# A change to a kernel

A Trainium2 kernel in raw Bass. Each change is traced through the code before it is run; then its result is given, and at the end why.

## The inputs

From the reference program:

~~~python
kernel_name = 'mk_adaln_attn_ffn_d1_seqx_r8_682e4a'
~~~

The reference program's inputs, by name, type and shape:

~~~text
x: float32 [4, 256, 256]
fside_BxSxS_0: float32 [4, 256, 256]
cond_512: float32 [4, 64]
L0_cond_w: float32 [256]
L0_cond_u: float32 [256]
L0_attn_w_qkv: float32 [768, 256]
L0_attn_b_qkv: float32 [768]
L0_attn_w_out: float32 [256, 256]
L0_attn_b_out: float32 [256]
L0_cond2_w: float32 [256]
L0_cond2_u: float32 [256]
L0_ffn_W_up: float32 [1024, 256]
L0_ffn_W_gate: float32 [1024, 256]
L0_ffn_W_down: float32 [256, 1024]
~~~

## The kernel

This version passes the check below. Parts that the changes do not touch are left out, as marked.

~~~python
from contextlib import ExitStack
import concourse.bass as bass
from concourse import mybir
from concourse.alu_op_type import AluOpType as ALU
ACT = mybir.ActivationFunctionType
AX = mybir.AxisListType
F32 = mybir.dt.float32
F16 = mybir.dt.float16
BF16 = mybir.dt.bfloat16
P = 128
B, T, C = 4, 256, 256
TD = 64
H, HD = 16, 16
E = 1024
CT = C // P
QT = T // P
ET = E // P
EG = 2
NG = ET // EG
CW = CT * T
HP = H // 2
NJ = HP // CT
NT = 6
RING = 3
HI_ACT = (0, 2, 3, 5)
LO_POOL = (1, 3)
SOFTMAX_SCALE = HD ** -0.5
CLAMP = 30.0
DEN_MIN = 1e-8
QUANT_EPS = 1e-8
X_SCALE = 16.0
ROUND = 1.5 * 2 ** 23
MASKED = -1e30
STACK = 64
ROW_MAX = STACK - 1
HALF_ONES = 0x3C003C00
V_W, V_U, V_BQ, V_BK, V_BO, V_COLS = 0, 4, 8, 10, 12, 14
def build(nc, x_d, k_d, cond_d, vec_d, bv_d, wqkv_d, wo_d, wup_d, wgate_d, wdown_d, out_d):
    with ExitStack() as ctx:
        def sb(name, shape, dt=F32):
            return ctx.enter_context(nc.sbuf_tensor(name, shape, dt))
        def sem(name):
            return ctx.enter_context(nc.semaphore(name))
# ... lines 44 to 52 left out
        identity = sb("identity", [P, P])
# ... lines 54 to 75 left out
        wkv2 = sb("wkv2", [P, B, CW])
        halves = sb("halves", [P, 2, 2, CT, T], F16)
        stack = sb("stack", [P, 2, HP, T], F16)
        v_sb = sb("v_sb", [P, QT, H, HD])
        v_hi = sb("v_hi", [P, QT, H, HD + 1], F16)
        v_lo = sb("v_lo", [P, QT, H, HD], F16)
        row_max = sb("row_max", [P, QT, H])
        neg_max = sb("neg_max", [H, T], F16)
        probs = sb("probs", [P, RING, 2 * 512])
        probs_hi = sb("probs_hi", [P, NT, 2 * 512], F16)
        probs_lo = sb("probs_lo", [P, NT, 2 * 512], F16)
        row_rec = sb("row_rec", [P, QT, H])
        heads = sb("heads", [P, QT, H, HD])
        heads_t = sb("heads_t", [P, CT, T])
        sig_x1 = sb("sig_x1", [P, CW])
        x2_hi = sb("x2_hi", [P, CT, T], F16)
# ... lines 92 to 102 left out
        wide = [ctx.enter_context(nc.psum_tensor(f"wide{i}", [P, 2, 512], F32)) for i in range(2)]
        attn_ps = ctx.enter_context(nc.psum_tensor("attn_ps", [P, QT, 512], F32))
        acc_ps = ctx.enter_context(nc.psum_tensor("acc_ps", [P, CT, T], F32))
        turn_ps = ctx.enter_context(nc.psum_tensor("turn_ps", [P, CT, T], F32))
        k_in0, k_in, x_in0, x_in, small_in, bv_in, wqkv_in, wo_in = (
            sem(n) for n in ("k_in0", "k_in", "x_in0", "x_in", "small_in", "bv_in", "wqkv_in", "wo_in"))
        w_in = [sem(f"w_in{i}") for i in range(3)]
        blank, zeros_q, ident_made, masks_made, v_ones = (
            sem(n) for n in ("blank", "zeros_q", "ident_made", "masks_made", "v_ones"))
        tsum_done, tf_done, half_done, expw_done, decayw_done, decay_done, gain_done, sigx_done = (
            sem(n) for n in ("tsum_done", "tf_done", "half_done", "expw_done", "decayw_done",
                             "decay_done", "gain_done", "sigx_done"))
# ... lines 115 to 124 left out
        recn_done = [sem(f"recn_done{c}") for c in range(2)]
        numsig_done, wkv1_done, wkv2_done = (sem(n) for n in ("numsig_done", "wkv1_done", "wkv2_done"))
        qk_done, hi_done, lo_done = ([sem(f"{n}_{side}") for side in "qk"] for n in ("proj_done", "hi_done", "lo_done"))
        v_proj_done, v_done, stack_free, stack_in, max_row_in = (
            sem(n) for n in ("v_proj_done", "v_done", "stack_free", "stack_in", "max_row_in"))
        score_done, max_done, max_turned, neg_done, score_t_done, prob_done, av_done = (
            sem(n) for n in ("score_done", "max_done", "max_turned", "neg_done", "score_t_done",
                             "prob_done", "av_done"))
        vsum_done, vhi_done, probhi_dve, problo_dve, problo_pool, expt_done, tfsum_done = (
            sem(n) for n in ("vsum_done", "vhi_done", "probhi_dve", "problo_dve", "problo_pool",
                             "expt_done", "tfsum_done"))
        rowrec_done, heads_done, heads_turned, heads_t_done, proj_done, x1_done = (
            sem(n) for n in ("rowrec_done", "heads_done", "heads_turned", "heads_t_done",
                             "proj_done", "x1_done"))
        sigx1_done, x2_done, x2hi_done, x2lo_done = (
            sem(n) for n in ("sigx1_done", "x2_done", "x2hi_done", "x2lo_done"))
        abs_done, abs_total, scale_done, inv_done, scaled_done, round_done, tern_done = (
# ... lines 142 to 145 left out
        ug_done, hid_done, hidhi_done, hidlo_done, down_done, y_done, y_out_in = (
            sem(n) for n in ("ug_done", "hid_done", "hidhi_done", "hidlo_done",
                             "down_done", "y_done", "y_out_in"))
        HI_DVE = tuple(j for j in range(NT) if j not in HI_ACT)
        LO_DVE = tuple(j for j in range(NT) if j not in LO_POOL)
        def upto(tiles, b, j):
            return len(tiles) * b + tiles.index(j) + 1
        def after_first(b):
            return not isinstance(b, int) or b > 0
        def high_ready(engine, b, j):
            if j in HI_ACT:
                engine.wait_ge(prob_done, NT * b + j + 1)
            else:
                engine.wait_ge(probhi_dve, upto(HI_DVE, b, j))
        def low_ready(engine, b, j):
            if j in LO_POOL:
                engine.wait_ge(problo_pool, upto(LO_POOL, b, j))
            else:
                engine.wait_ge(problo_dve, upto(LO_DVE, b, j))
        SPREAD = ((0, 0), (1, 0), (0, 1))
        def flat(ap):
            return ap.rearrange("p a b -> p (a b)")
        block = ctx.enter_context(nc.Block())
        @block.sync
        def _(sp):
            sp.dma_start(k_t[:, 0], k_d[:, 0]).then_inc(k_in0, 16)
            sp.dma_start(vec[:, :], vec_d).then_inc(small_in, 16)
            sp.dma_start(cond_b[:, :, :], cond_d.partition_broadcast(P)).then_inc(small_in, 16)
            sp.dma_start(x_t[:, 0], x_d[:, 0]).then_inc(x_in0, 16)
            sp.dma_start(wqkv[:, :, :], wqkv_d).then_inc(wqkv_in, 16)
            sp.dma_start(bv_b[:, :], bv_d.partition_broadcast(P)).then_inc(bv_in, 16)
            sp.dma_start(k_t[:, 1:B], k_d[:, 1:B]).then_inc(k_in, 16)
            sp.dma_start(x_t[:, 1:B], x_d[:, 1:B]).then_inc(x_in, 16)
            for i, w_d in enumerate((wup_d, wgate_d, wdown_d)):
                sp.dma_start(w_raw[i][:, :], w_d).then_inc(w_in[i], 16)
            sp.dma_start(wo[:, :, :], wo_d).then_inc(wo_in, 16)
            sp.wait_ge(zeros_q, 1)
            with sp.Fori(1, B + 1) as batch:
                sp.wait_ge(stack_free, batch)
                for side in (1, 0):
                    sp.wait_ge(hi_done[side], batch)
                    for r, parts in enumerate(SPREAD):
                        if parts[side] == 0:
                            sp.dma_start(stack[r::4, side, :, :], halves[:, side, 0, :, :]).then_inc(stack_in, 16)
                for side in (1, 0):
                    sp.wait_ge(lo_done[side], batch)
                    for r, parts in enumerate(SPREAD):
                        if parts[side] == 1:
                            sp.dma_start(stack[r::4, side, :, :], halves[:, side, 1, :, :]).then_inc(stack_in, 16)
                sp.wait_ge(neg_done, batch)
                sp.dma_start(stack[ROW_MAX::STACK, 0, :, :], neg_max[:, :]).then_inc(max_row_in, 16)
            for b in range(B):
                sp.wait_ge(y_done, b + 1)
                sp.dma_start(out_d[:, b], x_t[:, b]).then_inc(y_out_in, 16)
            sp.wait_ge(y_out_in, 16 * B)
        @block.gpsimd
        def _(pool):
            def scan_input(b):
                nc.gpsimd.tensor_tensor(ek[:, 0, :], ek[:, 1, :], flat(k_t[:, b]), ALU.mult).then_inc(ekv_done, 1)
            def low_values(b):
                pool.wait_ge(vhi_done, b + 1)
                nc.gpsimd.tensor_tensor(v_lo[:, :, :, :], v_sb[:, :, :, :], v_hi[:, :, :, 0:HD],
                                        ALU.subtract).then_inc(v_done, 1)
            def differences(b, c):
                e = extra[:, c]
                nc.gpsimd.tensor_tensor(e[:, 1, :], e[:, 1, :], ek[:, 1, :], ALU.subtract).then_inc(dif_done, 1)
            def extra_products(b, c):
                e = extra[:, c]
                pool.wait_ge(dif_done, 2 * b + c + 1)
                nc.gpsimd.tensor_tensor(e[:, 0, :], e[:, 1, :], flat(k_t[:, b]), ALU.mult).then_inc(extra_done, 1)
            def add_extra(c, b):
                pool.wait_ge(extra_done, 2 * b + 1 + c)
                pool.wait_ge(fwd_done[c], 4 * b + 4)
                nc.gpsimd.tensor_tensor(fwd[c][:, :, :], fwd[c][:, :, :], extra[:, c],
                                        ALU.add).then_inc(fwd_extra[c], 1)
            def sums(c, b):
                pool.wait_ge(fwd_extra[c], b + 1)
                pool.wait_ge(bwd_done[c], 4 * b + 4)
                nc.gpsimd.tensor_tensor(bwd[c][:, :, :], bwd[c][:, :, :], fwd[c][:, :, :],
                                        ALU.add).then_inc(sum_done[c], 1)
            def gate_first(b):
                pool.wait_ge(sigx_done, min(b, 1) + 1)
                pool.wait_ge(sum_done[0], b + 1)
                nc.gpsimd.tensor_tensor(bwd[0][:, 0, :], bwd[0][:, 0, :], sig_x[:, b],
                                        ALU.mult).then_inc(numsig_done, 1)
            def low_hidden(b, g):
                pool.wait_ge(hidhi_done, NG * b + g + 1)
                nc.gpsimd.tensor_tensor(hid_lo[:, g % 2], hid[:, g % 2], hid_hi[:, g % 2],
                                        ALU.subtract).then_inc(hidlo_done, 1)
            def low_probs(b, j):
                high_ready(pool, b, j)
                nc.gpsimd.tensor_tensor(probs_lo[:, j, :], probs[:, j % RING, :], probs_hi[:, j, :],
                                        ALU.subtract).then_inc(problo_pool, 1)
            nc.gpsimd.memset(identity[:, :], 0.0).then_inc(blank, 1)
            nc.gpsimd.memset(mask_qk[:, :], 0.0).then_inc(blank, 1)
            nc.gpsimd.memset(mask_kq[:, :], 0.0).then_inc(blank, 1)
            nc.gpsimd.memset(ones[:, :], 1.0).then_inc(ident_made, 1)
            nc.gpsimd.memset(stack[:, 0].bitcast(mybir.dt.uint32), 0).then_inc(zeros_q, 1)
            nc.gpsimd.memset(stack[:, 1].bitcast(mybir.dt.uint32), HALF_ONES).then_inc(stack_free, 1)
            nc.gpsimd.memset(v_hi[:, :, :, HD:HD + 1], 1.0).then_inc(v_ones, 1)
            pool.wait_ge(ex_exp, 1)
            differences(0, 0)
            extra_products(0, 0)
# ... lines 249 to 262 left out
            for b in range(B):
# ... lines 264 to 274 left out
                if more:
                    differences(b + 1, 1)
                    extra_products(b + 1, 1)
                low_values(b)
                if b:
                    for g in range(NG):
                        low_hidden(b - 1, g)
                if not b:
                    gate_first(b + 1)
                for j in LO_POOL:
                    low_probs(b, j)
                if more:
                    add_extra(1, b + 1)
                    sums(1, b + 1)
        @block.scalar
        def _(act):
            def exp_wkv(b, first=False):
                act.wait_ge(z_done, 5 if first else 10)
                if not first:
                    act.wait_ge(bwd_done[1], 4 * b)
                    act.wait_ge(fwd_extra[1], b)
                nc.scalar.activation(ek[:, 1, :], flat(z_k[:, 0 if first else b - 1]), ACT.Exp)
                nc.scalar.activation(extra[:, :, 1, :], z_u[:, 0 if first else b - 1].rearrange("p w c t -> p w (c t)"),
                                     ACT.Exp).then_inc(ex_exp, 1)
            def first_reciprocal(c, b):
                act.wait_ge(den_done[c], b + 1)
                nc.scalar.activation(rec[c][:, :], bwd[c][:, 1, :], ACT.Ln).then_inc(log_done[c], 1)
                act.wait_ge(log_done[c], b + 1)
                nc.scalar.activation(rec[c][:, :], rec[c][:, :], ACT.Exp, scale=-1.0).then_inc(rec_done[c], 1)
# ... lines 304 to 312 left out
            def silu_up(b, e):
                act.wait_ge(ug_done, ET * b + e + 1)
                nc.scalar.activation(silu[:, e % 2], attn_ps[:, e % 2, 0:T], ACT.Silu,
                                     scale=up_scale[:, 0:1]).then_inc(silu_done, 1)
# ... lines 317 to 321 left out
            def minus_maxima(b):
                act.wait_ge(max_turned, b + 1)
                nc.scalar.activation(neg_max[:, :], turn_ps[0:H, 0, :], ACT.Copy, scale=-1.0).then_inc(neg_done, 1)
            def exp_probs(b, j):
                act.wait_ge(score_t_done, NT * b + j + 1)
                if j in HI_ACT:
                    nc.scalar.activation(probs_hi[:, j, :], flat(wide[j % 2][:, :, :]), ACT.Exp, scale=SOFTMAX_SCALE)
                if j >= RING:
                    low_ready(act, b, j - RING)
                nc.scalar.activation(probs[:, j % RING, :], flat(wide[j % 2][:, :, :]), ACT.Exp,
                                     scale=SOFTMAX_SCALE).then_inc(prob_done, 1)
            def turned_heads(b):
                act.wait_ge(heads_turned, b + 1)
                nc.scalar.activation(heads_t[:, :, :], turn_ps[:, :, :], ACT.Copy).then_inc(heads_t_done, 1)
            def sigmoid_x1(b):
                act.wait_ge(x1_done, 2 * b + 2)
                nc.scalar.activation(sig_x1[:, :], flat(x_t[:, b]), ACT.Exp, scale=-1.0).then_inc(negx1_exp, 1)
                act.wait_ge(negx1_exp, b + 1)
                nc.scalar.activation(sig_x1[:, :], sig_x1[:, :], ACT.Ln, bias=1.0).then_inc(x1_log, 1)
                act.wait_ge(x1_log, b + 1)
                nc.scalar.activation(sig_x1[:, :], sig_x1[:, :], ACT.Exp, scale=-1.0).then_inc(sigx1_done, 1)
# ... lines 343 to 350 left out
            def log_and_exp():
                nc.scalar.preload_act_table_set("natural_log_exp_and_others")
# ... lines 353 to 370 left out
            def scale_weights(i):
                act.wait_ge(inv_done, 1)
                nc.scalar.activation(w_raw[i][:, :], w_raw[i][:, :], ACT.Copy,
                                     scale=w_inv[:, i:i + 1], bias=ROUND).then_inc(scaled_done, 1)
            def step(b, ffn=True, more=True):
                if ffn:
                    if more:
                        exp_wkv(b + 1)
                    turned_heads(b - 1)
                    first_reciprocal(1, b)
                    sigmoid_x1(b - 1)
                    if more:
                        first_reciprocal(0, b + 1)
                    nc.scalar.preload_act_table(ACT.Silu)
                    for e in range(3):
                        silu_up(b - 1, e)
                    high_hidden(b - 1, 0)
                minus_maxima(b)
                if ffn:
                    for e in range(3, ET):
                        silu_up(b - 1, e)
                        if e % EG == 0:
                            high_hidden(b - 1, e // EG - 1)
                    high_hidden(b - 1, NG - 1)
                    log_and_exp()
                for j in range(NT):
                    if not ffn and j == 0:
                        scale_weights(0)
                        scale_weights(1)
                    if not ffn and j == 2:
                        scale_weights(2)
                    exp_probs(b, j)
                    if not ffn and j == 0:
                        first_reciprocal(0, b + 1)
                    if more and j == (3 if ffn else 5):
                        high_halves(b + 1, 1)
                if more:
                    high_halves(b + 1, 0)
# ... lines 409 to 413 left out
            with act.Fori(1, B - 1) as b:
                step(b)
            step(B - 1, more=False)
            turned_heads(B - 1)
            sigmoid_x1(B - 1)
            nc.scalar.preload_act_table(ACT.Silu)
            for e in range(ET):
                silu_up(B - 1, e)
        @block.vector
        def _(dve):
# ... lines 424 to 434 left out
            def exponents(lo, hi):
                nc.vector.tensor_scalar(z_k[:, 0:hi - lo], k_t[:, lo:hi], CLAMP, None, ALU.min).then_inc(z_done, 1)
                for c in range(2):
                    for ct in range(CT):
                        u = vec[:, V_U + 2 * c + ct:V_U + 2 * c + ct + 1]
                        nc.vector.tensor_scalar(z_u[:, 0:hi - lo, c, ct, :], k_t[:, lo:hi, ct, :],
                                                u, CLAMP, ALU.add, ALU.min).then_inc(z_done, 1)
            def scan_input(b):
                dve.wait_ge(ex_exp, b + 1)
                nc.vector.tensor_tensor(ek[:, 0, :], ek[:, 1, :], flat(k_t[:, b]), ALU.mult).then_inc(ekv_done, 1)
            def scans(c, b, backward, parts=(1, 0)):
                dve.wait_ge(ex_exp, b + 1)
                if c == 1 and backward and after_first(b):
                    dve.wait_ge(wkv2_done, b)
                for half in parts:
                    if half == 0:
                        dve.wait_ge(ekv_done, b + 1)
                    for ct in range(CT):
                        scan(c, b, half, ct, backward)
            def sums(c, b):
                dve.wait_ge(fwd_extra[c], b + 1)
                dve.wait_ge(bwd_done[c], 4 * b + 4)
                nc.vector.tensor_tensor(bwd[c][:, :, :], bwd[c][:, :, :], fwd[c][:, :, :],
                                        ALU.add).then_inc(sum_done[c], 1)
            def bound_denominator(c, b):
                dve.wait_ge(sum_done[c], b + 1)
                nc.vector.tensor_scalar(bwd[c][:, 1, :], bwd[c][:, 1, :], DEN_MIN, None,
                                        ALU.max).then_inc(den_done[c], 1)
# ... lines 463 to 480 left out
            def low_halves(b, side):
# ... lines 482 to 485 left out
                for ct in range(CT):
                    lo = nc.vector.scalar_tensor_tensor(
                        halves[:, side, 1, ct, :], bank[:, ct, :], vec[:, bias + ct:bias + ct + 1],
                        halves[:, side, 0, ct, :], ALU.add, ALU.subtract)
                lo.then_inc(lo_done[side], 1)
            def values(b):
                dve.wait_ge(v_proj_done, b + 1)
                bias = bv_b[:, :].rearrange("p (h d) -> p h d", h=H)
                for kt in range(QT):
                    src = wide[1][:, 0, kt * C:(kt + 1) * C].rearrange("p (h d) -> p h d", h=H)
                    nc.vector.tensor_tensor(v_sb[:, kt], src, bias, ALU.add).then_inc(vsum_done, 1)
                dve.wait_ge(vsum_done, 2 * b + 2)
                if after_first(b):
                    dve.wait_ge(av_done, b)
                    dve.wait_ge(v_done, b)
                nc.vector.tensor_copy(v_hi[:, :, :, 0:HD], v_sb[:, :, :, :]).then_inc(vhi_done, 1)
            def maxima(b, j):
                if j == 0 and after_first(b):
                    dve.wait_ge(max_turned, b)
                dve.wait_ge(score_done, NT * b + j + 1)
                if j < 2:
                    qt, pair0, per = 0, 4 * j, 4
                else:
                    qt, pair0, per = 1, 2 * (j - 2), 2
                out = row_max[:, qt, :].rearrange("p (a q) -> p a q", a=2)[:, :, pair0:pair0 + per]
                src = wide[j % 2][:, :, :].rearrange("p a (q k) -> p a q k", q=per)
                nc.vector.tensor_reduce(out, src, AX.X, ALU.max).then_inc(max_done, 1)
            def high_probs(b, j):
                dve.wait_ge(prob_done, NT * b + j + 1)
                nc.vector.tensor_copy(probs_hi[:, j, :], probs[:, j % RING, :]).then_inc(probhi_dve, 1)
            def low_probs(b, j):
                high_ready(dve, b, j)
                nc.vector.tensor_tensor(probs_lo[:, j, :], probs[:, j % RING, :], probs_hi[:, j, :],
                                        ALU.subtract).then_inc(problo_dve, 1)
            def normalize(b):
                dve.wait_ge(av_done, b + 1)
                got = attn_ps[:, :, 0:H * (HD + 1)].rearrange("p q (h e) -> p q h e", h=H)
                nc.vector.reciprocal(row_rec[:, :, :], got[:, :, :, HD]).then_inc(rowrec_done, 1)
                dve.wait_ge(rowrec_done, b + 1)
                nc.vector.tensor_tensor(heads[:, :, :, :], got[:, :, :, 0:HD],
                                        row_rec[:, :, :].unsqueeze(3).broadcast_to([P, QT, H, HD]),
                                        ALU.mult).then_inc(heads_done, 1)
            def residual(b):
                dve.wait_ge(proj_done, b + 1)
                for ct in range(CT):
                    nc.vector.scalar_tensor_tensor(x_t[:, b, ct, :], acc_ps[:, ct, :],
                                                   vec[:, V_BO + ct:V_BO + ct + 1], x_t[:, b, ct, :],
                                                   ALU.add, ALU.add).then_inc(x1_done, 1)
# ... lines 534 to 587 left out
            dve.wait_ge(x_in0, 16)
            dve.wait_ge(ex_exp, 1)
            exponents(1, B)
            values(0)
            for j in range(NT):
                maxima(0, j)
            dve.wait_ge(abs_total, 1)
# ... lines 595 to 605 left out
            def round_weights(i):
                dve.wait_ge(scaled_done, i + 1)
                nc.vector.tensor_scalar(w_tern[i][:, :], w_raw[i][:, :], -ROUND, 1.0,
                                        ALU.add, ALU.min).then_inc(round_done, 1)
                dve.wait_ge(round_done, i + 1)
                nc.vector.tensor_scalar(w_tern[i][:, :], w_tern[i][:, :], -1.0, None, ALU.max).then_inc(tern_done, 1)
            def step(b, ffn=True, more=True):
                if ffn:
                    normalize(b - 1)
                    values(b)
                    bound_denominator(1, b)
                if more:
                    scans(0, b + 1, False)
                    scans(0, b + 1, True)
                if ffn:
                    residual(b - 1)
                    maxima(b, 0)
                    maxima(b, 1)
                    if more:
                        bound_denominator(0, b + 1)
                    ffn_input(b - 1)
                    maxima(b, 2)
                    maxima(b, 3)
                    gate(b - 1, 0)
                    maxima(b, 4)
                    gate(b - 1, 1)
                    maxima(b, 5)
                    gate(b - 1, 2)
                    for stage in range(3):
                        if more:
                            divide(0, b + 1, (stage,))
                        gate(b - 1, stage + 3)
                    divide(1, b, (0, 1))
                    gate(b - 1, 6)
                    gate(b - 1, 7)
                    divide(1, b, (2,))
                else:
                    divide(1, b)
                    sums(0, b + 1)
                    bound_denominator(0, b + 1)
                for j in range(NT):
                    if j in HI_DVE:
                        high_probs(b, j)
                    if j in LO_DVE:
                        low_probs(b, j)
                    if not ffn and j in (0, 2, 3):
                        round_weights(max(j - 1, 0))
                    if j == 0 and ffn:
                        finish(b - 1)
                    if j == 1 and not ffn:
                        divide(0, b + 1)
                    if j == 1 and more:
                        scans(1, b + 1, False)
                    if j == 2 and more:
                        scans(1, b + 1, True)
                    if j == 4 and more and ffn:
                        low_halves(b + 1, 1)
                if not ffn:
                    low_halves(b + 1, 1)
                if more:
                    low_halves(b + 1, 0)
# ... lines 667 to 686 left out
        def _(pe):
# ... lines 688 to 702 left out
            def values(b):
                if after_first(b):
                    pe.wait_ge(prob_done, NT * b)
                for kt in range(QT):
                    for dt in range(CT):
                        mm = nc.tensor.matmul(wide[1][:, 0, kt * C:(kt + 1) * C], wkv1[:, dt, kt * P:(kt + 1) * P],
                                              wqkv[:, dt, 2 * C:3 * C], start=(kt == 0 and dt == 0),
                                              stop=(dt == CT - 1), skip_group_check=True)
                mm.then_inc(v_proj_done, 1)
            def keep_busy(n, bank=attn_ps[:, 1, :]):
                for _ in range(n):
                    nc.tensor.matmul(bank, identity_b[:, :],
                                     mask_kq[:, :].unsqueeze(1).broadcast_to([P, 4, P]), start=True, stop=True)
# ... lines 716 to 743 left out
            def rows(side, a, pair, n, lo, hi):
                return stack[STACK * a:STACK * a + n, side, pair, lo:hi]
            def scores(b, j):
                if j == 0:
                    pe.wait_ge(stack_in, 32 * len(SPREAD) * (b + 1))
                if j == 1:
                    pe.wait_ge(vsum_done, 2 * (b + 1))
                if j >= 2:
                    pe.wait_ge(max_done, NT * b + j - 1)
                pair0, per, width = (4 * j, 4, P) if j < 2 else (2 * (j - 2), 2, T)
                q0 = 0 if j < 2 else P
                tile = wide[j % 2][:, :, :].rearrange("p a (q k) -> p a q k", q=per)
                for a in range(2):
                    nc.tensor.matmul(tile[:, a, :, width - P:width], identity_b[:, :],
                                     mask_qk[:, :].unsqueeze(1).broadcast_to([P, per, P]),
                                     start=True, stop=False, skip_group_check=True)
                for i in range(per):
                    for a in range(2):
                        mm = nc.tensor.matmul(tile[:, a, i, :], rows(0, a, pair0 + i, ROW_MAX, q0, q0 + P),
                                              rows(1, a, pair0 + i, ROW_MAX, 0, width),
                                              start=False, stop=True, skip_group_check=True)
                mm.then_inc(score_done, 1)
# ... lines 766 to 771 left out
            def score_t(b, j):
# ... lines 773 to 782 left out
                for i in range(per):
                    for a in range(2):
                        mm = nc.tensor.matmul(tile[:, a, i, :],
                                              rows(1, a, pair0 + i, STACK, k0, k0 + P),
                                              rows(0, a, pair0 + i, STACK, T - width, T),
                                              start=False, stop=True, skip_group_check=True)
                mm.then_inc(score_t_done, 1)
            def weigh(b, j):
                if j == 0:
                    pe.wait_ge(v_done, b + 1)
                    if after_first(b):
                        pe.wait_ge(hid_done, ET * b)
                high_ready(pe, b, j)
                low_ready(pe, b, j)
                pair0, per = (2 * j, 2) if j < 4 else (4 * (j - 4), 4)
                kt = 0 if j < 4 else 1
                hi, lo = (t[:, j, :].rearrange("p (a s q) -> p a s q", a=2, s=per)
                          for t in (probs_hi, probs_lo))
                for i in range(2 * per):
                    h = 2 * pair0 + i
                    for qt in ((0, 1) if j < 4 else (1,)):
                        q0 = qt * P if j < 4 else 0
                        at = h * (HD + 1)
                        for p, v, n in ((hi, v_hi, HD + 1), (hi, v_lo, HD), (lo, v_hi, HD + 1)):
                            mm = nc.tensor.matmul(attn_ps[:, qt, at:at + n], p[:, i % 2, i // 2, q0:q0 + P],
                                                  v[:, kt, h, :], start=(j == 0 and h == 0 and p is hi and v is v_hi),
                                                  stop=(p is lo and (qt == 0 or j >= 4)), skip_group_check=True)
                if j == NT - 4:
                    mm.then_inc(stack_free, 1)
                if j == NT - 1:
                    mm.then_inc(av_done, 1)
            def turn_heads(b):
                pe.wait_ge(heads_done, b + 1)
                pe.wait_ge(neg_done, b + 1)
                for qt in range(QT):
                    for ct in range(CT):
                        src = heads[:, qt, ct * 8:(ct + 1) * 8, :].rearrange("p h d -> p (h d)")
                        mm = nc.tensor.transpose(turn_ps[:, ct, qt * P:(qt + 1) * P], src, identity[:, :])
                mm.then_inc(heads_turned, 1)
            def project(b):
                pe.wait_ge(heads_t_done, b + 1)
                for et in range(CT):
                    for dt in range(CT):
                        mm = nc.tensor.matmul(acc_ps[:, et, :], wo[:, dt, et * P:(et + 1) * P], heads_t[:, dt, :],
                                              start=(et == 0 and dt == 0), stop=(dt == CT - 1),
                                              skip_group_check=True)
                mm.then_inc(proj_done, 1)
# ... lines 830 to 843 left out
            keep_busy(0)
            pe.wait_ge(abs_done, 3)
            nc.tensor.matmul(acc_ps[:, 0, 0:3], ones[:, :], abs_sum[:, :], start=True, stop=True).then_inc(abs_total, 1)
            pe.wait_ge(v_ones, 1)
            def step(b, ffn=True, more=True):
                if ffn:
                    turn_heads(b - 1)
                    keep_busy(4)
                    project(b - 1)
                    for j in range(4):
                        scores(b, j)
                    keep_busy(3)
                    up_gate(b - 1, 0)
                    scores(b, 4)
                    up_gate(b - 1, 1)
                    scores(b, 5)
                    up_gate(b - 1, 2)
                    turn_maxima(b)
                    for e in range(3, ET):
                        up_gate(b - 1, e)
                        if e in (5, 7):
                            down(b - 1, e // EG - 2)
                score_t(b, 0)
                score_t(b, 1)
                if ffn:
                    down(b - 1, 2)
                    down(b - 1, 3)
                score_t(b, 2)
                if more and ffn:
                    queries_or_keys(b + 1, 1)
                score_t(b, 3)
                weigh(b, 0)
                score_t(b, 4)
                weigh(b, 1)
                score_t(b, 5)
                if not ffn:
                    queries_or_keys(b + 1, 1)
                if more:
                    queries_or_keys(b + 1, 0)
                weigh(b, 2)
                weigh(b, 3)
                weigh(b, 4)
                weigh(b, 5)
                if more:
                    values(b + 1)
# ... lines 889 to 891 left out
            with pe.Fori(1, B - 1) as b:
                step(b)
            step(B - 1, more=False)
            keep_busy(5, wide[1][:, 1, :])
            turn_heads(B - 1)
            keep_busy(4)
            project(B - 1)
            keep_busy(12)
            for e in range(ET):
# ... lines 901 to 905 left out
def kernel(x, fside_BxSxS_0, cond_512, L0_cond_w, L0_cond_u, L0_attn_w_qkv, L0_attn_b_qkv, L0_attn_w_out,
# ... lines 907 to 910 left out
    def tiles_first(a):
        a = np.asarray(a)
        return np.ascontiguousarray(a.reshape(a.shape[0] // P, P, -1).transpose(1, 0, 2))
    def tokens(a):
        return np.ascontiguousarray(np.asarray(a).reshape(B, T, CT, P).transpose(3, 0, 2, 1))
    ct, a, i, j = np.meshgrid(np.arange(CT), np.arange(2), np.arange(HD), np.arange(NJ), indexing="ij")
    order = ((2 * CT * j + 2 * ct + a) * HD + i).reshape(-1)
    order = np.concatenate([order, C + order, 2 * C + np.arange(C)])
    bias = np.asarray(L0_attn_b_qkv)[order].reshape(3, C)
    vectors = np.stack([np.asarray(v) for v in (L0_cond_w, L0_cond2_w, L0_cond_u, L0_cond2_u,
                                                bias[0], bias[1], L0_attn_b_out)])
    arrays = {
        "x_d": tokens(x),
        "k_d": tokens(fside_BxSxS_0),
        "cond_d": np.ascontiguousarray(np.asarray(cond_512)),
        "vec_d": np.ascontiguousarray(vectors.reshape(V_COLS, P).T),
        "bv_d": np.ascontiguousarray(bias[2]),
        "wqkv_d": tiles_first(np.asarray(L0_attn_w_qkv)[order].T),
        "wo_d": tiles_first(np.asarray(L0_attn_w_out).T),
        "wup_d": tiles_first(np.asarray(L0_ffn_W_up).T).reshape(P, -1),
        "wgate_d": tiles_first(np.asarray(L0_ffn_W_gate).T).reshape(P, -1),
        "wdown_d": tiles_first(np.asarray(L0_ffn_W_down).T).reshape(P, -1),
    }
    nc = bacc.Bacc("TRN2", target_bir_lowering=False, num_devices=1)
    aps = [nc.dram_tensor(n, a.shape, mybir.dt.from_np(a.dtype), kind="ExternalInput").ap()
           for n, a in arrays.items()]
    out = nc.dram_tensor("out_d", (P, B, CT, T), F32, kind="ExternalOutput").ap()
# ... lines 938 to 942 left out
~~~

## The check

Each version is built for the chip and then run in the instruction-level simulator with its race detector on. The run must end, and the outputs must be finite and agree with the reference within bounds. A version can fail by a data race, a semaphore race, a deadlock, NaN or inf, wrong values, a read of memory that it has not written, or a refusal by the build. The simulator fills memory that was never written with NaN and refuses most reads of bytes that still belong to an earlier tile.

## Change 1, to the kernel above

~~~diff
--- before.py
+++ after.py
@@ -21,9 +21,7 @@
 HP = H // 2
 NJ = HP // CT
 NT = 6
-RING = 3
-HI_ACT = (0, 2, 3, 5)
-LO_POOL = (1, 3)
+PAIR = 2 * HD
 SOFTMAX_SCALE = HD ** -0.5
 CLAMP = 30.0
 DEN_MIN = 1e-8
@@ -76,16 +74,12 @@
         wkv2 = sb("wkv2", [P, B, CW])
         halves = sb("halves", [P, 2, 2, CT, T], F16)
         stack = sb("stack", [P, 2, HP, T], F16)
-        v_sb = sb("v_sb", [P, QT, H, HD])
-        v_hi = sb("v_hi", [P, QT, H, HD + 1], F16)
-        v_lo = sb("v_lo", [P, QT, H, HD], F16)
+        v_pad = sb("v_pad", [P, QT, PAIR * H + HD])
+        ones_pad = sb("ones_pad", [P, PAIR + HD])
         row_max = sb("row_max", [P, QT, H])
         neg_max = sb("neg_max", [H, T], F16)
-        probs = sb("probs", [P, RING, 2 * 512])
-        probs_hi = sb("probs_hi", [P, NT, 2 * 512], F16)
-        probs_lo = sb("probs_lo", [P, NT, 2 * 512], F16)
-        row_rec = sb("row_rec", [P, QT, H])
-        heads = sb("heads", [P, QT, H, HD])
+        probs = sb("probs", [P, NT, 2 * 512])
+        row_rec = sb("row_rec", [P, CW])
         heads_t = sb("heads_t", [P, CT, T])
         sig_x1 = sb("sig_x1", [P, CW])
         x2_hi = sb("x2_hi", [P, CT, T], F16)
@@ -107,8 +101,8 @@
         k_in0, k_in, x_in0, x_in, small_in, bv_in, wqkv_in, wo_in = (
             sem(n) for n in ("k_in0", "k_in", "x_in0", "x_in", "small_in", "bv_in", "wqkv_in", "wo_in"))
         w_in = [sem(f"w_in{i}") for i in range(3)]
-        blank, zeros_q, ident_made, masks_made, v_ones = (
-            sem(n) for n in ("blank", "zeros_q", "ident_made", "masks_made", "v_ones"))
+        blank, zeros_q, ident_made, masks_made, v_zeros, v_ones = (
+            sem(n) for n in ("blank", "zeros_q", "ident_made", "masks_made", "v_zeros", "v_ones"))
         tsum_done, tf_done, half_done, expw_done, decayw_done, decay_done, gain_done, sigx_done = (
             sem(n) for n in ("tsum_done", "tf_done", "half_done", "expw_done", "decayw_done",
                              "decay_done", "gain_done", "sigx_done"))
@@ -125,17 +119,14 @@
         recn_done = [sem(f"recn_done{c}") for c in range(2)]
         numsig_done, wkv1_done, wkv2_done = (sem(n) for n in ("numsig_done", "wkv1_done", "wkv2_done"))
         qk_done, hi_done, lo_done = ([sem(f"{n}_{side}") for side in "qk"] for n in ("proj_done", "hi_done", "lo_done"))
-        v_proj_done, v_done, stack_free, stack_in, max_row_in = (
-            sem(n) for n in ("v_proj_done", "v_done", "stack_free", "stack_in", "max_row_in"))
+        v_proj_done, stack_free, stack_in, max_row_in = (
+            sem(n) for n in ("v_proj_done", "stack_free", "stack_in", "max_row_in"))
         score_done, max_done, max_turned, neg_done, score_t_done, prob_done, av_done = (
             sem(n) for n in ("score_done", "max_done", "max_turned", "neg_done", "score_t_done",
                              "prob_done", "av_done"))
-        vsum_done, vhi_done, probhi_dve, problo_dve, problo_pool, expt_done, tfsum_done = (
-            sem(n) for n in ("vsum_done", "vhi_done", "probhi_dve", "problo_dve", "problo_pool",
-                             "expt_done", "tfsum_done"))
-        rowrec_done, heads_done, heads_turned, heads_t_done, proj_done, x1_done = (
-            sem(n) for n in ("rowrec_done", "heads_done", "heads_turned", "heads_t_done",
-                             "proj_done", "x1_done"))
+        vsum_done, expt_done, tfsum_done = (sem(n) for n in ("vsum_done", "expt_done", "tfsum_done"))
+        rowlog_done, rowrec_done, heads_t_done, proj_done, x1_done = (
+            sem(n) for n in ("rowlog_done", "rowrec_done", "heads_t_done", "proj_done", "x1_done"))
         sigx1_done, x2_done, x2hi_done, x2lo_done = (
             sem(n) for n in ("sigx1_done", "x2_done", "x2hi_done", "x2lo_done"))
         abs_done, abs_total, scale_done, inv_done, scaled_done, round_done, tern_done = (
@@ -146,22 +137,8 @@
         ug_done, hid_done, hidhi_done, hidlo_done, down_done, y_done, y_out_in = (
             sem(n) for n in ("ug_done", "hid_done", "hidhi_done", "hidlo_done",
                              "down_done", "y_done", "y_out_in"))
-        HI_DVE = tuple(j for j in range(NT) if j not in HI_ACT)
-        LO_DVE = tuple(j for j in range(NT) if j not in LO_POOL)
-        def upto(tiles, b, j):
-            return len(tiles) * b + tiles.index(j) + 1
         def after_first(b):
             return not isinstance(b, int) or b > 0
-        def high_ready(engine, b, j):
-            if j in HI_ACT:
-                engine.wait_ge(prob_done, NT * b + j + 1)
-            else:
-                engine.wait_ge(probhi_dve, upto(HI_DVE, b, j))
-        def low_ready(engine, b, j):
-            if j in LO_POOL:
-                engine.wait_ge(problo_pool, upto(LO_POOL, b, j))
-            else:
-                engine.wait_ge(problo_dve, upto(LO_DVE, b, j))
         SPREAD = ((0, 0), (1, 0), (0, 1))
         def flat(ap):
             return ap.rearrange("p a b -> p (a b)")
@@ -202,10 +179,6 @@
         def _(pool):
             def scan_input(b):
                 nc.gpsimd.tensor_tensor(ek[:, 0, :], ek[:, 1, :], flat(k_t[:, b]), ALU.mult).then_inc(ekv_done, 1)
-            def low_values(b):
-                pool.wait_ge(vhi_done, b + 1)
-                nc.gpsimd.tensor_tensor(v_lo[:, :, :, :], v_sb[:, :, :, :], v_hi[:, :, :, 0:HD],
-                                        ALU.subtract).then_inc(v_done, 1)
             def differences(b, c):
                 e = extra[:, c]
                 nc.gpsimd.tensor_tensor(e[:, 1, :], e[:, 1, :], ek[:, 1, :], ALU.subtract).then_inc(dif_done, 1)
@@ -232,17 +205,16 @@
                 pool.wait_ge(hidhi_done, NG * b + g + 1)
                 nc.gpsimd.tensor_tensor(hid_lo[:, g % 2], hid[:, g % 2], hid_hi[:, g % 2],
                                         ALU.subtract).then_inc(hidlo_done, 1)
-            def low_probs(b, j):
-                high_ready(pool, b, j)
-                nc.gpsimd.tensor_tensor(probs_lo[:, j, :], probs[:, j % RING, :], probs_hi[:, j, :],
-                                        ALU.subtract).then_inc(problo_pool, 1)
             nc.gpsimd.memset(identity[:, :], 0.0).then_inc(blank, 1)
             nc.gpsimd.memset(mask_qk[:, :], 0.0).then_inc(blank, 1)
             nc.gpsimd.memset(mask_kq[:, :], 0.0).then_inc(blank, 1)
             nc.gpsimd.memset(ones[:, :], 1.0).then_inc(ident_made, 1)
             nc.gpsimd.memset(stack[:, 0].bitcast(mybir.dt.uint32), 0).then_inc(zeros_q, 1)
             nc.gpsimd.memset(stack[:, 1].bitcast(mybir.dt.uint32), HALF_ONES).then_inc(stack_free, 1)
-            nc.gpsimd.memset(v_hi[:, :, :, HD:HD + 1], 1.0).then_inc(v_ones, 1)
+            nc.gpsimd.memset(v_pad[:, :, :], 0.0).then_inc(v_zeros, 1)
+            nc.gpsimd.memset(ones_pad[:, 0:HD], 0.0).then_inc(v_ones, 1)
+            nc.gpsimd.memset(ones_pad[:, HD:PAIR], 1.0).then_inc(v_ones, 1)
+            nc.gpsimd.memset(ones_pad[:, PAIR:PAIR + HD], 0.0).then_inc(v_ones, 1)
             pool.wait_ge(ex_exp, 1)
             differences(0, 0)
             extra_products(0, 0)
@@ -275,14 +247,11 @@
                 if more:
                     differences(b + 1, 1)
                     extra_products(b + 1, 1)
-                low_values(b)
                 if b:
                     for g in range(NG):
                         low_hidden(b - 1, g)
                 if not b:
                     gate_first(b + 1)
-                for j in LO_POOL:
-                    low_probs(b, j)
                 if more:
                     add_extra(1, b + 1)
                     sums(1, b + 1)
@@ -324,15 +293,17 @@
                 nc.scalar.activation(neg_max[:, :], turn_ps[0:H, 0, :], ACT.Copy, scale=-1.0).then_inc(neg_done, 1)
             def exp_probs(b, j):
                 act.wait_ge(score_t_done, NT * b + j + 1)
-                if j in HI_ACT:
-                    nc.scalar.activation(probs_hi[:, j, :], flat(wide[j % 2][:, :, :]), ACT.Exp, scale=SOFTMAX_SCALE)
-                if j >= RING:
-                    low_ready(act, b, j - RING)
-                nc.scalar.activation(probs[:, j % RING, :], flat(wide[j % 2][:, :, :]), ACT.Exp,
+                if j == 0 and after_first(b):
+                    act.wait_ge(av_done, b)
+                nc.scalar.activation(probs[:, j, :], flat(wide[j % 2][:, :, :]), ACT.Exp,
                                      scale=SOFTMAX_SCALE).then_inc(prob_done, 1)
-            def turned_heads(b):
-                act.wait_ge(heads_turned, b + 1)
-                nc.scalar.activation(heads_t[:, :, :], turn_ps[:, :, :], ACT.Copy).then_inc(heads_t_done, 1)
+            def row_reciprocals(b):
+                act.wait_ge(av_done, b + 1)
+                if after_first(b):
+                    act.wait_ge(heads_t_done, b)
+                nc.scalar.activation(row_rec[:, :], attn_ps[:, 1, :], ACT.Ln).then_inc(rowlog_done, 1)
+                act.wait_ge(rowlog_done, b + 1)
+                nc.scalar.activation(row_rec[:, :], row_rec[:, :], ACT.Exp, scale=-1.0).then_inc(rowrec_done, 1)
             def sigmoid_x1(b):
                 act.wait_ge(x1_done, 2 * b + 2)
                 nc.scalar.activation(sig_x1[:, :], flat(x_t[:, b]), ACT.Exp, scale=-1.0).then_inc(negx1_exp, 1)
@@ -376,7 +347,7 @@
                 if ffn:
                     if more:
                         exp_wkv(b + 1)
-                    turned_heads(b - 1)
+                    row_reciprocals(b - 1)
                     first_reciprocal(1, b)
                     sigmoid_x1(b - 1)
                     if more:
@@ -414,7 +385,7 @@
             with act.Fori(1, B - 1) as b:
                 step(b)
             step(B - 1, more=False)
-            turned_heads(B - 1)
+            row_reciprocals(B - 1)
             sigmoid_x1(B - 1)
             nc.scalar.preload_act_table(ACT.Silu)
             for e in range(ET):
@@ -490,15 +461,13 @@
                 lo.then_inc(lo_done[side], 1)
             def values(b):
                 dve.wait_ge(v_proj_done, b + 1)
+                if after_first(b):
+                    dve.wait_ge(av_done, b)
                 bias = bv_b[:, :].rearrange("p (h d) -> p h d", h=H)
                 for kt in range(QT):
                     src = wide[1][:, 0, kt * C:(kt + 1) * C].rearrange("p (h d) -> p h d", h=H)
-                    nc.vector.tensor_tensor(v_sb[:, kt], src, bias, ALU.add).then_inc(vsum_done, 1)
-                dve.wait_ge(vsum_done, 2 * b + 2)
-                if after_first(b):
-                    dve.wait_ge(av_done, b)
-                    dve.wait_ge(v_done, b)
-                nc.vector.tensor_copy(v_hi[:, :, :, 0:HD], v_sb[:, :, :, :]).then_inc(vhi_done, 1)
+                    out = v_pad[:, kt, HD:].rearrange("p (h d) -> p h d", h=H)[:, :, 0:HD]
+                    nc.vector.tensor_tensor(out, src, bias, ALU.add).then_inc(vsum_done, 1)
             def maxima(b, j):
                 if j == 0 and after_first(b):
                     dve.wait_ge(max_turned, b)
@@ -510,21 +479,10 @@
                 out = row_max[:, qt, :].rearrange("p (a q) -> p a q", a=2)[:, :, pair0:pair0 + per]
                 src = wide[j % 2][:, :, :].rearrange("p a (q k) -> p a q k", q=per)
                 nc.vector.tensor_reduce(out, src, AX.X, ALU.max).then_inc(max_done, 1)
-            def high_probs(b, j):
-                dve.wait_ge(prob_done, NT * b + j + 1)
-                nc.vector.tensor_copy(probs_hi[:, j, :], probs[:, j % RING, :]).then_inc(probhi_dve, 1)
-            def low_probs(b, j):
-                high_ready(dve, b, j)
-                nc.vector.tensor_tensor(probs_lo[:, j, :], probs[:, j % RING, :], probs_hi[:, j, :],
-                                        ALU.subtract).then_inc(problo_dve, 1)
             def normalize(b):
-                dve.wait_ge(av_done, b + 1)
-                got = attn_ps[:, :, 0:H * (HD + 1)].rearrange("p q (h e) -> p q h e", h=H)
-                nc.vector.reciprocal(row_rec[:, :, :], got[:, :, :, HD]).then_inc(rowrec_done, 1)
                 dve.wait_ge(rowrec_done, b + 1)
-                nc.vector.tensor_tensor(heads[:, :, :, :], got[:, :, :, 0:HD],
-                                        row_rec[:, :, :].unsqueeze(3).broadcast_to([P, QT, H, HD]),
-                                        ALU.mult).then_inc(heads_done, 1)
+                nc.vector.tensor_tensor(flat(heads_t[:, :, :]), attn_ps[:, 0, :], row_rec[:, :],
+                                        ALU.mult).then_inc(heads_t_done, 1)
             def residual(b):
                 dve.wait_ge(proj_done, b + 1)
                 for ct in range(CT):
@@ -588,6 +546,7 @@
             dve.wait_ge(x_in0, 16)
             dve.wait_ge(ex_exp, 1)
             exponents(1, B)
+            dve.wait_ge(v_zeros, 1)
             values(0)
             for j in range(NT):
                 maxima(0, j)
@@ -611,9 +570,9 @@
                 nc.vector.tensor_scalar(w_tern[i][:, :], w_tern[i][:, :], -1.0, None, ALU.max).then_inc(tern_done, 1)
             def step(b, ffn=True, more=True):
                 if ffn:
-                    normalize(b - 1)
                     values(b)
                     bound_denominator(1, b)
+                    normalize(b - 1)
                 if more:
                     scans(0, b + 1, False)
                     scans(0, b + 1, True)
@@ -644,10 +603,6 @@
                     sums(0, b + 1)
                     bound_denominator(0, b + 1)
                 for j in range(NT):
-                    if j in HI_DVE:
-                        high_probs(b, j)
-                    if j in LO_DVE:
-                        low_probs(b, j)
                     if not ffn and j in (0, 2, 3):
                         round_weights(max(j - 1, 0))
                     if j == 0 and ffn:
@@ -789,36 +744,28 @@
                 mm.then_inc(score_t_done, 1)
             def weigh(b, j):
                 if j == 0:
-                    pe.wait_ge(v_done, b + 1)
+                    pe.wait_ge(vsum_done, 2 * b + 2)
                     if after_first(b):
                         pe.wait_ge(hid_done, ET * b)
-                high_ready(pe, b, j)
-                low_ready(pe, b, j)
-                pair0, per = (2 * j, 2) if j < 4 else (4 * (j - 4), 4)
-                kt = 0 if j < 4 else 1
-                hi, lo = (t[:, j, :].rearrange("p (a s q) -> p a s q", a=2, s=per)
-                          for t in (probs_hi, probs_lo))
-                for i in range(2 * per):
-                    h = 2 * pair0 + i
-                    for qt in ((0, 1) if j < 4 else (1,)):
-                        q0 = qt * P if j < 4 else 0
-                        at = h * (HD + 1)
-                        for p, v, n in ((hi, v_hi, HD + 1), (hi, v_lo, HD), (lo, v_hi, HD + 1)):
-                            mm = nc.tensor.matmul(attn_ps[:, qt, at:at + n], p[:, i % 2, i // 2, q0:q0 + P],
-                                                  v[:, kt, h, :], start=(j == 0 and h == 0 and p is hi and v is v_hi),
-                                                  stop=(p is lo and (qt == 0 or j >= 4)), skip_group_check=True)
+                pe.wait_ge(prob_done, NT * b + j + 1)
+                per, kt, q0 = (2, 0, 0) if j < 4 else (4, 1, P)
+                prob = probs[:, j, :].rearrange("p (a s q) -> p a s q", a=2, s=per)
+                for first in range(0, 2 * per, 4):
+                    for what in range(2):
+                        for i in range(first, first + 4):
+                            h = (4 * j if j < 4 else 8 * (j - 4)) + i
+                            lo, ct, second = 32 * (i % 4), h // 8, h // 4 % 2
+                            at = PAIR * h + HD * (1 - second)
+                            left = (v_pad[:, kt, at:at + PAIR] if what == 0
+                                    else ones_pad[:, HD * (1 - second):HD * (1 - second) + PAIR])
+                            mm = nc.tensor.matmul(attn_ps[lo:lo + 32, what, ct * T + q0:(ct + 1) * T], left,
+                                                  prob[:, i % 2, i // 2, :], start=(j == 0),
+                                                  stop=(second == 1 and (j >= 4 or q0 == 0)),
+                                                  skip_group_check=True)
                 if j == NT - 4:
                     mm.then_inc(stack_free, 1)
                 if j == NT - 1:
                     mm.then_inc(av_done, 1)
-            def turn_heads(b):
-                pe.wait_ge(heads_done, b + 1)
-                pe.wait_ge(neg_done, b + 1)
-                for qt in range(QT):
-                    for ct in range(CT):
-                        src = heads[:, qt, ct * 8:(ct + 1) * 8, :].rearrange("p h d -> p (h d)")
-                        mm = nc.tensor.transpose(turn_ps[:, ct, qt * P:(qt + 1) * P], src, identity[:, :])
-                mm.then_inc(heads_turned, 1)
             def project(b):
                 pe.wait_ge(heads_t_done, b + 1)
                 for et in range(CT):
@@ -844,11 +791,10 @@
             keep_busy(0)
             pe.wait_ge(abs_done, 3)
             nc.tensor.matmul(acc_ps[:, 0, 0:3], ones[:, :], abs_sum[:, :], start=True, stop=True).then_inc(abs_total, 1)
-            pe.wait_ge(v_ones, 1)
+            pe.wait_ge(v_ones, 3)
             def step(b, ffn=True, more=True):
                 if ffn:
-                    turn_heads(b - 1)
-                    keep_busy(4)
+                    keep_busy(4, wide[1][:, 1, :])
                     project(b - 1)
                     for j in range(4):
                         scores(b, j)
@@ -892,9 +838,7 @@
             with pe.Fori(1, B - 1) as b:
                 step(b)
             step(B - 1, more=False)
-            keep_busy(5, wide[1][:, 1, :])
-            turn_heads(B - 1)
-            keep_busy(4)
+            keep_busy(9, wide[1][:, 1, :])
             project(B - 1)
             keep_busy(12)
             for e in range(ET):
@@ -917,6 +861,7 @@
     order = ((2 * CT * j + 2 * ct + a) * HD + i).reshape(-1)
     order = np.concatenate([order, C + order, 2 * C + np.arange(C)])
     bias = np.asarray(L0_attn_b_qkv)[order].reshape(3, C)
+    turned = np.arange(C).reshape(CT, 2, 4, HD).transpose(0, 2, 1, 3).reshape(-1)
     vectors = np.stack([np.asarray(v) for v in (L0_cond_w, L0_cond2_w, L0_cond_u, L0_cond2_u,
                                                 bias[0], bias[1], L0_attn_b_out)])
     arrays = {
@@ -926,7 +871,7 @@
         "vec_d": np.ascontiguousarray(vectors.reshape(V_COLS, P).T),
         "bv_d": np.ascontiguousarray(bias[2]),
         "wqkv_d": tiles_first(np.asarray(L0_attn_w_qkv)[order].T),
-        "wo_d": tiles_first(np.asarray(L0_attn_w_out).T),
+        "wo_d": tiles_first(np.asarray(L0_attn_w_out).T[turned]),
         "wup_d": tiles_first(np.asarray(L0_ffn_W_up).T).reshape(P, -1),
         "wgate_d": tiles_first(np.asarray(L0_ffn_W_gate).T).reshape(P, -1),
         "wdown_d": tiles_first(np.asarray(L0_ffn_W_down).T).reshape(P, -1),
~~~

### Trace

1. The hunks, in order.
- Constants: `RING`, `HI_ACT`, `LO_POOL` go; `PAIR = 32` comes.
- SBUF: `v_sb`, `v_hi`, `v_lo`, `probs_hi`, `probs_lo`, `heads` go; `v_pad` [128,2,528] and `ones_pad` [128,48] come; `probs` becomes 6 slots; `row_rec` becomes [128,512].
- Semaphores: `v_zeros` and `rowlog_done` come; the v, high/low and heads ones go.
- Pool: four new memsets; `low_values` and `low_probs` go.
- Scalar: one exp per tile; `row_reciprocals` replaces `turned_heads`.
- Vector: `values` writes `v_pad`; `normalize` writes `heads_t` and moves after `bound_denominator(1, b)`.
- PE: `weigh` gives transposed output in 32-partition slices; `turn_heads` goes; `keep_busy` moves bank.
- Host: `wo_d` rows are permuted by `turned`.

2. Space. Removed and old sizes: 2048+1088+1024+3·12288+128+2048 = 43200 bytes per partition. New: 4224+192+24576+2048 = 31040. SBUF use shrinks, and PSUM tensors are unchanged.

3. `v_pad` layout. `v_pad[:, kt, HD:]` has 512 columns, viewed as h=16 by d=32, with 0:16 written. V of head h sits at 32h+16..32h+32, with zeros at 32h..32h+16 and at 512..528. For `second`=0, `at`=32h+16 yields [V, 0]; for `second`=1, `at`=32h yields [0, V]. `ones_pad` is 0 | 1 | 0, so slices 16:48 and 0:32 match. Head 15 has second=1, at=480, end 512, inside the buffer.

4. Who writes these bytes first? The `v_pad` memset increments `v_zeros`; Vector runs `dve.wait_ge(v_zeros, 1)` before `values(0)`; PE reads after `pe.wait_ge(vsum_done, 2 * b + 2)`, which carries that order. Three `ones_pad` memsets bring `v_ones` to 3, and PE waits for 3. The memsets precede `pool.wait_ge(ex_exp, 1)`, so no cycle arises there.

5. Head indices in `weigh`. j=0: h=0..3, ct=0, second=0, q columns 0..255. j=1: h=4..7, second=1. j=2: h=8..11, ct=1. j=3: h=12..15. j=4: h=0..7, kt=1, columns 128..255. j=5: h=8..15, columns 384..511. Probability views are 2·2·256 and 2·4·128, both 1024. The mapping `i % 2`, `i // 2` with h=4j+i equals the old `2 * pair0 + i`.

6. Do the start flags erase a partial sum? At j=0 each quadrant × bank receives exactly one matmul, with start=True. The Trainium skill's PSUM page says this clears the whole bank's bits on the written quadrant. j=1 adds to columns 0..255, its zero half adding zero; j=2 meets clear bits in 256..511 and overwrites; j=3 adds; j=4 and j=5 add on set bits. Groups sharing a quadrant never restart it. Sums are complete.

7. Are 32-row outputs at 0/32/64/96 legal? Operands are fp32, K=128, M=32, N=256 or 128, and each output stays in one 2 KiB bank. The Trainium skill's TensorE page places the column tile by the output start partition and lists exactly these four. No explicit tile position is printed; the builder's inference is not shown, so this remains a residual risk, not a finding.

8. Host permutation. Partition 32·(h%4)+16·second+d holds head feature 128ct+64·second+16(h%4)+d. `turned` takes (ct, 2, 4, HD) to (ct, 4, 2, HD), the same order. Output features and `V_BO` are untouched. `flat(heads_t)` is ct·256+q, matching `attn_ps[:, 0, :]`.

9. Row sums. Bank 1 gets ones · probs in all 128 rows and 512 columns, so `ACT.Ln` sees every element written. The causal diagonal keeps each sum positive after maximum subtraction; exp(-ln) is its reciprocal. Table set: `log_and_exp()` ran before the preceding exps, and `first_reciprocal` needs the same pair.

10. `row_rec` and `heads_t` reuse. Ln to Exp in place is held by `rowlog_done`. For b-1=0 in the loop, `heads_t_done >= 0` passes; at b=2 it needs 1, given by normalize(0); at the tail, 3. PE's read of `heads_t` ends in `proj_done`, which `residual(b-1)` awaits before the next `normalize`. The final `normalize` call lies in left-out lines.

11. `probs` reuse. `exp_probs(b, 0)` waits `av_done >= b`, after the last weigh of b-1; later slots follow it in the Scalar stream. PE waits `prob_done >= 6b+j+1` per tile. `v_pad` rewriting likewise waits `av_done >= b` before either `vsum_done` write.

12. Could the moved normalize deadlock? `project(b-1)` now needs `bound_denominator(1, b)`, hence Pool `sums(1, b)` of Pool iteration b-1. For b=1 that needs `scans(1, 1)` from Vector step 0 and `gate_first(1)`. For b=2 it also needs `low_hidden(0, g)`, whose `hidhi_done` comes from Scalar step 1. None depends on normalize(b-1). Scalar reaches `row_reciprocals(b-1)` after `exp_wkv(b+1)`, whose thresholds `4 * b` and b concern batch b-1's scans and extras. That chain runs free.

13. `keep_busy(4, wide[1][:, 1, :])`: does a reader remain there? `exp_probs(b-1, 5)` does read that bank, but PE's `values(b)` already waited `prob_done >= 6b`. Vector `values(b)` reads `wide[1][:, 0]`, another bank. At the tail, `weigh(3, 5)` waited `prob_done` 24 before `keep_busy(9, ...)`.

14. `attn_ps` overwrites. `keep_busy(3)` on bank 1 and `up_gate` come after `project`'s wait on `heads_t_done`, which follows both Ln (through `rowrec_done`) and the multiply. `hid_done >= ET * b` still guards weigh against the gate readers.

15. Waits lost with `turn_heads`: `neg_done >= b`, protecting `turn_ps` before `turn_maxima(b)`. Scalar issues `minus_maxima(b-1)` ahead of `exp_probs(b-1, ...)`, and PE has waited `prob_done`; ScalarE is strict FIFO by the skill. The waits in `turn_maxima` and `score_t` are left out. `acc_ps` before `project`: `heads_t_done` still follows Scalar's `high_halves` and Vector's `low_halves` in their streams.

16. A wait lost on Pool: `vhi_done` preceded `low_hidden(b-1, 0)`. `hid_lo` was read by `down(b-2, ...)`; now `hidhi_done` follows Scalar's `av_done >= b` wait, and PE issued those downs before weigh(b-1). Pool's rewrites of `fwd` and `bwd` are tied to `fwd_done`, `bwd_done` and `sum_done`; lines 264 to 274 are left out.

17. Weighing: no printed line yields a fault. The riskiest access is the column-sliced accumulation in `attn_ps`, closed by `start=(j == 0)` touching each quadrant × bank once. Residual doubt rests on builder handling of partition 96 and unseen waits. The forecast is a pass.

Verdict before the run: it passes the check (chance of passing: 80 in 100).

### Result

The version passed the check. It also gave the right result on a Trainium2 chip.

## Why change 1 passed

A near version failed with a data race:

~~~text
PsumBankConflict: PSUM bank conflict (core 0): DVE READ(wide1) and the earlier PE WRITE(wide1) both use PSUM bank 3, partitions 0-31, and nothing orders them: the earlier instruction is PE instruction #242 and engine DVE is only synchronized with PE instructions through #239.
Prior Instruction I-1324 :  PE Matmult out=[dt.float32@wide1_set+512:[[1024, 128], [1, 512]]] in=[dt.bfloat16@mask_kq_set:[[128, 128], [0, 4], [1, 128]], dt.bfloat16@identity_b_set:[[128, 128], [1, 128]]] start_tensor_calc=True stop_tensor_calc=True tile_size=(128, 128) tile_position=(0, 0) 
[cut]
~~~

From that version to this one:

~~~diff
--- before.py
+++ after.py
@@ -665,5 +665,5 @@
                                               stop=(dt == CT - 1), skip_group_check=True)
                 mm.then_inc(v_proj_done, 1)
-            def keep_busy(n, bank=wide[1][:, 1, :]):
+            def keep_busy(n, bank=attn_ps[:, 1, :]):
                 for _ in range(n):
                     nc.tensor.matmul(bank, identity_b[:, :],
@@ -795,5 +795,5 @@
             def step(b, ffn=True, more=True):
                 if ffn:
-                    keep_busy(4)
+                    keep_busy(4, wide[1][:, 1, :])
                     project(b - 1)
                     for j in range(4):
@@ -839,5 +839,5 @@
                 step(b)
             step(B - 1, more=False)
-            keep_busy(9)
+            keep_busy(9, wide[1][:, 1, :])
             project(B - 1)
             keep_busy(12)
~~~

The easiest break is the PE filler work. `row_reciprocals` now reads `attn_ps[:, 1, :]` on Scalar before `project` waits for `heads_t_done`. The filler ahead of `project` therefore has to leave that bank: `keep_busy(4, wide[1][:, 1, :])`. The target is free there, because PE's earlier `values` waited `prob_done` at `NT * b`, after the last exp that reads `wide[1]`. Vector's `values` reads only `wide[1][:, 0]`.

The later `keep_busy(3)` has the opposite need. It follows `scores(b, 3)`, whose result `maxima(b, 3)` reads from `wide[1]`. Its default `bank=attn_ps[:, 1, :]` keeps it off that tile, and `project`'s wait on `heads_t_done` has already closed the Ln and the multiply on `attn_ps`.

The near version made `wide[1][:, 1, :]` the default. Its message shows a PE write at `wide1_set+512` fed by `mask_kq` and `identity_b`, which is `keep_busy`, against a DVE read of `wide1`. DVE is synchronized through #239 and the write is #242: likely the third matmul of `keep_busy(3)` after the last matmul of `scores(b, 3)`, against `maxima(b, 3)`. The message gives the rule, and the skill's PSUM page agrees: two engines may not use one bank and quadrant unordered.

The trace in hindsight. The forecast was right. Steps 13 and 14 decided it: 13 clears `wide[1][:, 1, :]` ahead of `project`, and 14 clears `attn_ps` bank 1 for `keep_busy(3)`. Neither asked what `keep_busy(3)` would meet in `wide[1]`.
Step 12 is false in "whose thresholds `4 * b` and b concern batch b-1's scans and extras". The call is `exp_wkv(b + 1)`, so the thresholds are 4(b+1) and b+1, and concern batch b. Those scans are issued in Vector step b-1, and that `add_extra` in Pool iteration b-1, so the conclusion stands.
Steps 10, 15 and 16 touch left-out lines. The result settles step 7's doubt over output slices starting at partitions 32, 64 and 96, in simulator and on chip.

To carry over. When filler matmuls move to another PSUM bank, check every call that takes the default bank as well as the edited call: for each, name the last reader of the target bank and the PE wait that covers it.
